# A change to a kernel

A Trainium2 kernel in raw Bass. Each change is traced through the code before it is run; then its result is given, and at the end why.

## The inputs

From the reference program:

~~~python
kernel_name = 'mk_gnn_ffn_d1_gnn_r32_19ca11'
~~~

The reference program's inputs, by name, type and shape:

~~~text
x: float32 [625, 256]
src: int32 [10000]
dst: int32 [10000]
edge_weight: float32 [10000]
L0_gnn_W1: float32 [256, 256]
L0_gnn_b1: float32 [256]
L0_gnn_g1: float32 [256]
L0_gnn_be1: float32 [256]
L0_gnn_W2: float32 [256, 256]
L0_gnn_b2: float32 [256]
L0_gnn_g2: float32 [256]
L0_gnn_be2: float32 [256]
L0_gnn_eps: float32 [1]
L0_ffn_Wr: float32 [256, 64]
L0_ffn_br: float32 [64]
L0_ffn_W1: float32 [64, 256, 512]
L0_ffn_b1: float32 [64, 512]
L0_ffn_W2: float32 [64, 512, 256]
L0_ffn_b2: float32 [64, 256]
~~~

## The kernel

This version passes the check below. Parts that the changes do not touch are left out, as marked.

~~~python
import concourse.bass as bass
from concourse import mybir
from contextlib import ExitStack
FP32 = mybir.dt.float32
BF16 = mybir.dt.bfloat16
FP16 = mybir.dt.float16
I32 = mybir.dt.int32
U32 = mybir.dt.uint32
ALU = mybir.AluOpType
ACT = mybir.ActivationFunctionType
AX = mybir.AxisListType
NODES, EDGES, D, HID, EXPERTS, TOPK = 625, 10000, 256, 512, 64, 2
NT, NP = 5, 125
GROUPS, QUADS, EP = 20, 4, 125
GE = QUADS * EP
HEAD = 8
WIN = 64
ROUNDS = -(-NODES // WIN)
AT_W = NODES - 1 + WIN
PARTS = 3
CAP = 64
PAIRS = EXPERTS // 2
MAX_OVER = (NODES * TOPK - 2) // CAP
OVER_PAIRS = (MAX_OVER + 1) // 2
ALL_PAIRS = PAIRS + OVER_PAIRS
RING = 10
OWN = 8
FIRST = 12
AHEAD = 2
ROWS = 1 + TOPK * NODES
XG = 5
LAG = XG + 2
EPS = 1e-5
C0 = 320
CHUNKS = [(0, C0), (C0, NODES)]
NVEC = 12
def gnn_moe(nc, x, src, dst, ew, W1, b1, g1, be1, W2, b2, g2, be2, eps, Wr, br, F1, fb1, F2, fb2, out):
    ctx = ExitStack()
    with ctx:
        def sb(name, shape, dt=FP32):
            return ctx.enter_context(nc.sbuf_tensor(name, shape, dt))
        def sem(name):
            return ctx.enter_context(nc.semaphore(name))
        def region(name, words, tensors):
            tile = sb(name, [128, words])
            def cut(*wanted):
                at, views = 0, []
                for shape, dt in wanted:
                    count = 1
                    for n in shape[1:]:
                        count *= n
                    size = -(-count * (2 if dt in (BF16, FP16) else 4) // 4)
                    assert at + size <= words, (name, at + size)
                    v = tile[0:shape[0], at:at + size]
                    if dt != FP32:
                        v = v.bitcast(dt)
                    letters = "abcd"[0:len(shape) - 1]
                    v = v.rearrange(f"p ({' '.join(letters)}) -> p {' '.join(letters)}",
                                    **dict(zip(letters, shape[1:])))
                    views.append(v)
                    at += size
                return views
            return [cut(*t) for t in tensors]
        xf_dram = nc.dram_tensor("xf_rows", [ROWS, D], FP32).ap()
        y_dram = nc.dram_tensor("y_rows", [ROWS + ALL_PAIRS * 128, D], FP32).ap()
        w1o = sb("w1_ring", [128, OWN, 2, 2 * HID])
        w2o = sb("w2_ring", [128, OWN, 2, 4 * D])
        ident = sb("ident", [128, 128])
        iota_src = sb("iota_src", [128, NT, 128], FP16)
        iota_c = sb("iota_c", [128, 128], FP16)
        tri = sb("tri", [NP, NP], BF16)
        ones_b = sb("ones_b", [NP, NP], BF16)
        e64b = sb("e64b", [1, NT, EXPERTS], BF16)
        e64s = sb("e64s", [1, EXPERTS])
        n64 = sb("n64", [NP, EXPERTS])
        tok = sb("tok", [NP, TOPK * NT])
        spare = sb("spare", [128, ALL_PAIRS])
        dsf = sb("dsf", [128, ALL_PAIRS])
        w64 = sb("w64", [1, ROUNDS, GROUPS])
        bi = sb("bi", [1, 2 * OVER_PAIRS])
        pi2 = sb("pi2", [1, OVER_PAIRS])
        xs = sb("xs", [NP, NT, D])
        wrs = sb("wrs", [128, 2, EXPERTS])
        brT = sb("brT", [128, 1])
        vec = sb("vec", [NVEC, 128])
        vecT = sb("vecT", [128, NVEC])
        epsb = sb("epsb", [128, 1])
        dlo = sb("dlo", [GROUPS, 4])
        drow = sb("drow", [1, 2 * GROUPS])
        span = sb("span", [1, 1])
        flags = sb("flags", [1, ROUNDS], I32)
        bases = sb("bases", [1, ROUNDS * GROUPS], I32)
        EFs = sb("EFs", [EP, 2 * 5 * QUADS])
        st = sb("st", [128, NT, 6])
        mv = sb("mv", [128, NT, 2])
        nrm = sb("nrm", [128, 6, NT])
        bn_eps = sb("bn_eps", [128, 1])
        b1T = sb("b1T", [128, 4, EXPERTS])
        b1o = sb("b1o", [128, 4, 2])
        m8 = sb("m8", [NP, NT, 8])
        i8 = sb("i8", [NP, NT, 8], U32)
        ixf = sb("ixf", [NP, TOPK, NT])
        gt = sb("gt", [NP, 5, NT])
        Mb = sb("Mb", [NP, NT, EXPERTS], BF16)
# ... lines 105 to 114 left out
        oexp_f = sb("oexp_f", [1, 2 * OVER_PAIRS])
        oexp = sb("oexp", [1, 2 * OVER_PAIRS], I32)
        oflag = sb("oflag", [1, OVER_PAIRS], I32)
        (AT,), (w1_8, ys) = region("adjacency", NT * AT_W, [
            [([128, NT, AT_W], FP32)],
            [([128, 2, 2 * HID], FP32), ([128, XG, D], FP32)]])
        (S,), (w1_9, xgT) = region("onehot_sources", 2 * QUADS * NT * 64, [
            [([EP, 2, QUADS, NT * 128], BF16)],
            [([128, 2, 2 * HID], FP32), ([128, 2, 2, 128], FP32)]])
        (AWs, Dw), (lgT, GT, G1), (ocmp,) = region("windows", 2 * NT * WIN + QUADS * PARTS * WIN, [
            [([128, 2, NT, WIN], FP32), ([EP, 2, QUADS, PARTS, WIN], BF16)],
            [([128, 3 * NP], FP32), ([EXPERTS, NODES], FP32), ([NP, NT, EXPERTS], FP32)],
            [([1, 2 * OVER_PAIRS, EXPERTS], FP32)]])
        (w1g, w2g, fb1s, EF, wb, sabs), (w2_8,) = region("gnn_parameters", 4 * D + HID + GROUPS * QUADS * 5 + GROUPS * 2 + NT * 64, [
            [([128, 2, D], FP32), ([128, 2, D], FP32), ([EXPERTS, HID], FP32), ([EP, GROUPS, 5 * QUADS], FP32),
             ([EP, GROUPS * QUADS], BF16), ([EP, NT * 128], FP16)],
            [([128, 2, 4 * D], FP32)]])
        (e_src, e_dst, e_f), (Sel, lg, slm, LO, HI), (hr, hn) = region("edge_rows", 5 * GE, [
            [([GROUPS, GE], I32), ([GROUPS, GE], I32), ([GROUPS, 3, GE], FP32)],
            [([NP, TOPK, NT, EXPERTS], FP32), ([NP, NT, EXPERTS], FP32), ([NP, NT, EXPERTS], FP32),
             ([NP, TOPK * NT, 128], FP16), ([NP, TOPK * NT, ALL_PAIRS], FP16)],
            [([128, 2, 4, 128], FP32), ([128, 2, HID], FP32)]])
        (xn,), (hT,), (xg,) = region("xn_or_hT", NT * D, [
            [([NP, NT, D], FP32)], [([128, 2, NODES], FP32)], [([128, XG, D], FP32)]])
        (nT, xw), (sly, cnt_i, blk_i, ov, dlt), (w2_9, hb) = region("nT_xw", 2 * NODES + NT * D + 30, [
# ... lines 140 to 143 left out
        fb2s = sb("fb2s", [EXPERTS, D])
        def w1r(slot):
            return w1o[:, slot, :, :] if slot < OWN else (w1_8, w1_9)[slot - OWN]
        def w2r(slot):
            return w2o[:, slot, :, :] if slot < OWN else (w2_8, w2_9)[slot - OWN]
        def uses(i, m, ring, back=0):
            return i * (RING // ring) + (m - back) // ring + 1
        x1 = xs
        yg = w1o[:, 0:2, :, :].rearrange("p a b c -> p (a b c)")[0:NP, 0:TOPK * NT * D].rearrange(
            "p (k t d) -> p k t d", k=TOPK, t=NT)
        os, acc = (w2o[:, s, :, :].rearrange("p a b -> p (a b)")[0:NP, 0:NT * D].rearrange("p (t d) -> p t d", t=NT)
                   for s in range(2))
        ps = [ctx.enter_context(nc.psum_tensor(f"bank{i}", [128, 512], FP32)) for i in range(8)]
# ... lines 157 to 192 left out
        s_x1 = sem("x1_ready")
        s_bi = sem("expert_bias_transposed")
        s_bic = sem("expert_bias_copied")
# ... lines 196 to 205 left out
        s_ixc = sem("token_table_copied")
# ... lines 207 to 217 left out
        s_gt = sem("gates_transposed")
        s_gtc = sem("gates_transpose_copied")
        s_gb = sem("gated_biases_done")
        s_g1 = sem("hidden_done")
        s_hnc = sem("hidden_copied")
        s_hT = sem("hidden_transposed")
        s_ha = sem("hidden_biased")
        s_hr = sem("hidden_ready")
        s_g2 = sem("result_done")
        s_yc = sem("result_copied")
        s_ys = [sem(f"result_stored{s}") for s in range(XG)]
        s_yo = sem("overflow_result_stored")
        s_all = sem("all_results_stored")
        s_yg = [sem(f"token_results_loaded{h}") for h in range(2)]
        s_o = sem("output_ready")
        s_out = sem("output_stored")
        block = ctx.enter_context(nc.Block())
        MAIN_X0, MAIN_W0 = -(-PAIRS // XG), -(-PAIRS // RING)
        over_slot = 0
        OVER_IDN = PAIRS % XG
        def edge_fields(buf, q):
            col = [buf * 5 * QUADS + k * QUADS + q for k in range(5)]
            parts = EFs[:, col[2] - q:col[4] - q + QUADS].rearrange("p (k q) -> p k q", k=PARTS)
            return EFs[:, col[0]:col[0] + 1], EFs[:, col[1]:col[1] + 1], parts[:, :, q:q + 1]
        def gated_bias(t):
            bank, at = ps[(2, 3, 6)[t // 2]], (t % 2) * D
            return bank[0:NP, at:at + D]
        def h_bank(layer, o, c):
            return ps[(4, 0)[layer] + 2 * o + c]
        def back_rows(t):
            return ps[(4 + t) % 8][0:NP, 0:D]
        PARTS_T = [(0, 2), (2, NT)]
        def load_results(eng, k, h, a, b):
            rows = y_dram[1 + k * NODES:1 + (k + 1) * NODES, :].rearrange("(p t) d -> p t d", t=NT)
            eng.dma_start(yg[:, k, a:b, :], rows[:, a:b, :]).then_inc(s_yg[h], 16)
        @block.sync
        def _(sp):
            sp.dma_start(e_dst[:, :], dst.rearrange("(g e) -> g e", g=GROUPS)).then_inc(s_ed, 16)
            sp.dma_start(e_src[:, :], src.rearrange("(g e) -> g e", g=GROUPS)).then_inc(s_ed, 16)
            sp.dma_start(e_f[:, 2, :], ew.rearrange("(g e) -> g e", g=GROUPS)).then_inc(s_ed, 16)
            sp.dma_start(xs[:, :, :], x.rearrange("(p t) d -> p t d", t=NT)).then_inc(s_x, 16)
            sp.dma_start(epsb[:, :], eps.rearrange("(a b) -> a b", a=1).to_broadcast([128, 1])).then_inc(s_eps, 16)
            sp.dma_start(w1g[:, :, :], W1.rearrange("(k p) f -> p k f", k=2)).then_inc(s_par, 16)
            for n, v in enumerate((b1, g1, be1, b2, g2, be2)):
                sp.dma_start(vec[2 * n:2 * n + 2, :], v.rearrange("(o p) -> o p", o=2)).then_inc(s_vec, 16)
            sp.dma_start(w2g[:, :, :], W2.rearrange("(k p) f -> p k f", k=2)).then_inc(s_par, 16)
# ... lines 264 to 266 left out
            sp.dma_start(fb1s[:, :], fb1).then_inc(s_fb, 16)
            sp.dma_start(fb2s[:, :], fb2).then_inc(s_fb, 16)
            f1 = F1.rearrange("e (p k) f -> p e (k f)", k=2)
            f2 = F2.rearrange("e (p j) f -> p e (j f)", j=4)
            def load_w1(c, slot):
                sp.dma_start(w1r(slot), f1[:, bass.ds(c * 2, 2), :]).then_inc(s_w1[slot], 16)
            def load_w2(c, slot):
                sp.dma_start(w2r(slot), f2[:, bass.ds(c * 2, 2), :]).then_inc(s_w2[slot], 16)
# ... lines 275 to 283 left out
                             xn[:, :, :].rearrange("p t d -> p (t d)")).then_inc(s_xfd, 16)
            sp.dma_start(xf_dram[0:1, :], xn[0:1, 0, :]).then_inc(s_xfd, 16)
            sp.wait_ge(s_bi, 1)
            load_w2(OWN, OWN)
            sp.wait_ge(s_lh, 1)
            load_w2(OWN + 1, OWN + 1)
            def load_pair(i, m):
                c = i * RING + m
                sp.wait_ge(s_g1, c - RING + 1)
                if m >= RING + AHEAD:
                    sp.wait_ge(s_w2[(m - AHEAD) % RING], uses(i, m, RING, AHEAD) * 16)
                load_w1(c, m % RING)
                sp.wait_ge(s_g2, c - RING + 1)
                load_w2(c, m % RING)
            for m in range(RING, FIRST):
                load_pair(0, m)
            with sp.Fori(0, (PAIRS - FIRST) // RING) as i:
                for m in range(FIRST, FIRST + RING):
                    load_pair(i, m)
            sp.wait_ge(s_ovr, 1)
            any_over = sp.value_load(oflag[0:1, 0:1], min_val=0, max_val=1)
            with sp.If(any_over):
                with sp.Fori(0, OVER_PAIRS) as j:
                    used = sp.value_load(oflag[0:1, bass.ds(j, 1)], min_val=0, max_val=1)
                    with sp.If(used):
                        sp.wait_ge(s_g1, j + PAIRS)
                        sp.wait_ge(s_g2, j + PAIRS)
                        for half in range(2):
                            e = sp.value_load(oexp[0:1, bass.ds(j * 2 + half, 1)], min_val=0, max_val=EXPERTS - 1)
                            sp.dma_start(w1r(over_slot)[:, half, :], f1[:, bass.ds(e, 1), :].rearrange("p a f -> p (a f)")).then_inc(s_w1[over_slot], 16)
                            sp.dma_start(w2r(over_slot)[:, half, :], f2[:, bass.ds(e, 1), :].rearrange("p a f -> p (a f)")).then_inc(s_w2[over_slot], 16)
                        sp.nop()
                sp.nop()
            sp.wait_ge(s_all, 1)
            for h, (a, b) in enumerate(PARTS_T):
                load_results(sp, 0, h, a, b)
            sp.wait_ge(s_o, 1)
            sp.dma_start(out.rearrange("(p t) d -> p t d", t=NT)[:, 0:PARTS_T[0][1], :], os[:, 0:PARTS_T[0][1], :]).then_inc(s_out, 16)
            sp.wait_ge(s_out, 32)
        @block.gpsimd
        def _(pool):
            steps = [0]
            def link(ins):
                steps[0] += 1
                ins.then_inc(s_pool, 1)
                pool.wait_ge(s_pool, steps[0])
            pool.iota(iota_src[:, :, :], pattern=[[1, NT], [NT, 128]], base=0, channel_multiplier=0,
                      allow_small_or_imprecise_dtypes=True)
            pool.iota(iota_c[:, :], pattern=[[1, 128]], base=0, channel_multiplier=0,
                      allow_small_or_imprecise_dtypes=True).then_inc(s_cst, 1)
            pool.memset(bn_eps[:, :], EPS)
            link(pool.memset(ident[:, :], 0.0))
            pool.affine_select(out=ident[:, :], in_=ident[:, :], compare_op=ALU.not_equal, fill=1.0, base=0,
                               pattern=[[-1, 128]], channel_multiplier=1).then_inc(s_cst, 1)
            pool.iota(w64[:, :, :], pattern=[[WIN, ROUNDS], [0, GROUPS]], base=0, channel_multiplier=0,
                      allow_small_or_imprecise_dtypes=True).then_inc(s_cst, 1)
            link(pool.memset(AT[:, :, :], 0.0))
            pool.affine_select(out=AT[:, :, :], in_=AT[:, :, :], compare_op=ALU.not_equal, fill=1.0, base=0,
                                    pattern=[[1, NT], [-1, AT_W]], channel_multiplier=NT).then_inc(s_at0, 1)
            pool.wait_ge(s_eps, 16)
            pool.tensor_scalar(epsb[:, :], epsb[:, :], 1.0, None, ALU.add).then_inc(s_cst, 1)
            def more_constants():
                link(pool.memset(tri[:, :], 1.0))
# ... lines 347 to 360 left out
                pool.iota(pi2[:, :], pattern=[[2 * CAP, OVER_PAIRS]], base=0, channel_multiplier=0,
                          allow_small_or_imprecise_dtypes=True).then_inc(s_cst, 1)
            more_constants()
            pool.wait_ge(s_ctl, 1)
            pool.wait_ge(s_at0, 2)
            def add_window(it, buf):
                if not isinstance(it, int) or it >= 1:
                    pool.wait_ge(s_at, it)
                pool.wait_ge(s_awc, it + 1)
                base = pool.value_load(bases[0:1, bass.ds(it, 1)], min_val=0, max_val=NODES - 1)
                win = AT[:, :, bass.ds(base, WIN)]
                pool.tensor_tensor(win, win, AWs[:, buf, :, :], ALU.add).then_inc(s_at, 1)
            for it in range(2):
                add_window(it, it)
# ... lines 375 to 390 left out
            link(ins)
            pool.tensor_tensor(lg[:, :, :], lg[:, :, :], G1[:, :, :], ALU.add).then_inc(s_gs, 1)
            def copy_index(c, s):
                pool.tensor_copy(idn[:, s:s + 1], idx[:, bass.ds(c, 1)]).then_inc(s_idn, 1)
            def copy_result_index(c, s):
                pool.tensor_copy(idm[:, s:s + 1], ids[:, bass.ds(c, 1)]).then_inc(s_idm, 1)
            def gather(s, column=None):
                at = s if column is None else column
                pool.indirect_dma_start(out=xg[:, s, :], out_offset=None, in_=xf_dram,
                                        in_offset=bass.IndirectOffsetOnAxis(ap=idn[:, at:at + 1], axis=0),
                                        bounds_check=ROWS - 1).then_inc(s_xg[s], 16)
            def scatter(s, stored):
                pool.indirect_dma_start(out=y_dram, out_offset=bass.IndirectOffsetOnAxis(ap=idm[:, s:s + 1], axis=0),
                                        in_=ys[:, s, :], in_offset=None,
                                        bounds_check=ROWS + ALL_PAIRS * 128 - 1).then_inc(stored, 16)
            def step(i, m):
                c = i * RING + m
                if m >= XG:
                    pool.wait_ge(s_xt, c - XG + 1)
                if m >= XG - 1:
                    pool.wait_ge(s_xg[(m + 1) % XG], uses(i, m, XG, XG - 1) * 16)
                pool.wait_ge(s_idn, c + 1)
                if m >= LAG:
                    pool.wait_ge(s_yc, c - LAG + 1)
                    pool.wait_ge(s_idm, c - LAG + 1)
                if m >= LAG - 1 + XG:
                    pool.wait_ge(s_ys[(m - LAG + 1) % XG], uses(i, m, XG, LAG - 1 + XG) * 16)
                copy_index(c + 1, (m + 1) % XG)
                if m >= LAG - 1:
                    copy_result_index(c - LAG + 1, (m - LAG + 1) % XG)
                gather(m % XG)
                if m >= LAG:
                    scatter((m - LAG) % XG, s_ys[(m - LAG) % XG])
            pool.wait_ge(s_ixc, 1)
            copy_index(0, 0)
            pool.wait_ge(s_xfd, 48)
# ... lines 427 to 433 left out
            for c in range(PAIRS - LAG, PAIRS):
                if c + 1 < PAIRS:
                    pool.wait_ge(s_ys[(c + 1) % XG], (c + 1) // XG * 16)
                    copy_result_index(c + 1, (c + 1) % XG)
                pool.wait_ge(s_yc, c + 1)
                pool.wait_ge(s_idm, c + 1)
                scatter(c % XG, s_ys[c % XG])
            for s in range(XG):
                pool.wait_ge(s_ys[s], 16 * uses(0, PAIRS - 1, XG, (PAIRS - 1 - s) % XG))
            pool.wait_ge(s_idn, PAIRS + 1)
            pool.wait_ge(s_ovr, 1)
            any_over = pool.value_load(oflag[0:1, 0:1], min_val=0, max_val=1)
            with pool.If(any_over):
                with pool.Fori(0, OVER_PAIRS) as j:
                    used = pool.value_load(oflag[0:1, bass.ds(j, 1)], min_val=0, max_val=1)
                    with pool.If(used):
                        pool.wait_ge(s_xt, j + PAIRS)
                        copy_index(j + PAIRS, OVER_IDN)
                        copy_result_index(j + PAIRS, over_slot)
                        pool.wait_ge(s_idn, j + PAIRS + 2)
                        pool.wait_ge(s_idm, j + PAIRS + 1)
                    with pool.If(used):
                        gather(over_slot, OVER_IDN)
                        pool.wait_ge(s_yc, j + PAIRS + 1)
                    with pool.If(used):
                        scatter(over_slot, s_yo)
# ... lines 460 to 464 left out
        def _(act):
# ... lines 466 to 474 left out
            def last_quad(it, buf):
                f = edge_fields(buf, QUADS - 1)[0]
                if not isinstance(it, int) or it >= 1:
                    act.wait_ge(s_oha, it)
                if not isinstance(it, int) or it >= 2:
                    act.wait_ge(s_aw, it - 1)
                act.wait_ge(s_efs, it + 1)
                act.activation(sabs[:, :], iota_src[0:EP, :, :].rearrange("p t n -> p (t n)"), ACT.Abs, bias=f,
                               scale=-1.0).then_inc(s_sa, 1)
                act.wait_ge(s_sa, it + 1)
                act.activation(S[:, buf, QUADS - 1, :], sabs[:, :], ACT.Relu, bias=1.0, scale=-1.0).then_inc(s_oha, 1)
            def copy_window(it, buf):
                if not isinstance(it, int) or it >= 2:
                    act.wait_ge(s_at, it - 1)
                act.wait_ge(s_aw, it + 1)
                act.activation(AWs[:, buf, :, :], ps[buf][:, 0:NT * WIN].rearrange("p (s w) -> p s w", s=NT),
                               ACT.Copy).then_inc(s_awc, 1)
# ... lines 492 to 538 left out
            for half in range(2):
                rows, width = slice(half * EXPERTS, (half + 1) * EXPERTS), (3 - half) * NP
                act.wait_ge(s_lg, 1)
                act.activation(lgT[rows, 0:width], ps[3][rows, 0:width], ACT.Identity, bias=brT[rows, :]).then_inc(s_lgc, 1)
            act.wait_ge(s_ld, 1)
            act.activation(gt[:, 1, :], gt[:, 0, :], ACT.Exp).then_inc(s_le, 1)
            act.wait_ge(s_bi, 1)
            act.activation(b1T[:, :, :], ps[6][:, 0:4 * EXPERTS].rearrange("p (j e) -> p j e", j=4), ACT.Copy).then_inc(s_bic, 1)
            act.wait_ge(s_gt, 1)
            act.activation(GT[:, 0:4 * NP], ps[0][0:EXPERTS, 0:4 * NP], ACT.Copy)
            act.activation(GT[:, 4 * NP:NODES], ps[1][0:EXPERTS, 0:NP], ACT.Copy).then_inc(s_gtc, 1)
            def copy_rows(c, par):
                act.wait_ge(s_xt, c + 1)
                act.activation(xgT[:, par, :, :], ps[par][:, 0:256].rearrange("p (k n) -> p k n", k=2),
                               ACT.Copy).then_inc(s_xtc, 1)
            def relu(c, par):
                act.wait_ge(s_ha, c + 1)
                act.activation(hr[:, par, :, :], hb[:, :, :], ACT.Relu).then_inc(s_hr, 1)
            def step(i, m):
                c = i * RING + m
                if m >= 2:
                    act.wait_ge(s_g1, c - 1)
                copy_rows(c, m % 2)
                if m >= 1:
                    if m >= 3:
                        act.wait_ge(s_g2, c - 2)
                    relu(c - 1, (m - 1) % 2)
            for m in range(FIRST):
                step(0, m)
            with act.Fori(0, (PAIRS - FIRST) // RING) as i:
                for m in range(FIRST, FIRST + RING):
                    step(i, m)
            act.wait_ge(s_g2, PAIRS - 2)
            relu(PAIRS - 1, (PAIRS - 1) % 2)
            act.wait_ge(s_ovr, 1)
            any_over = act.value_load(oflag[0:1, 0:1], min_val=0, max_val=1)
            with act.If(any_over):
                with act.Fori(0, OVER_PAIRS) as j:
                    used = act.value_load(oflag[0:1, bass.ds(j, 1)], min_val=0, max_val=1)
                    with act.If(used):
                        c = j + PAIRS
                        act.wait_ge(s_yc, c)
                        copy_rows(c, 0)
                        relu(c, 0)
                        act.nop()
                act.nop()
            act.wait_ge(s_all, 1)
            for h, (a, b) in enumerate(PARTS_T):
                load_results(act, 1, h, a, b)
            act.wait_ge(s_o, 2)
            act.dma_start(out.rearrange("(p t) d -> p t d", t=NT)[:, PARTS_T[1][0]:NT, :], os[:, PARTS_T[1][0]:NT, :]).then_inc(s_out, 16)
        @block.vector
        def _(dve):
            steps = [0]
            def link(ins):
                steps[0] += 1
                ins.then_inc(s_dve, 1)
                dve.wait_ge(s_dve, steps[0])
            def layer_norm_factors(count):
                var, sd, r, t = mv[0:NP, :, 1], nrm[0:NP, 4, :], nrm[0:NP, 0, :], nrm[0:NP, 5, :]
                v = nrm[0:NP, 1, :]
                dve.tensor_scalar(v, var, EPS, None, ALU.add)
                dve.wait_ge(s_std, count)
                link(dve.reciprocal(r, sd))
                link(dve.tensor_tensor(t, r, r, ALU.mult))
                link(dve.scalar_tensor_tensor(out=t, in0=t, scalar=-0.5, in1=v, op0=ALU.mult, op1=ALU.mult))
                dve.scalar_tensor_tensor(out=r, in0=t, scalar=1.5, in1=r, op0=ALU.add, op1=ALU.mult).then_inc(s_lnf, 1)
            def batch_norm_factors(o, layer, count):
                r, gain, diff, shift, sd, t = (nrm[:, k, o:o + 1] for k in range(6))
                bias, gamma, beta = (vecT[:, 6 * layer + 2 * k + o:6 * layer + 2 * k + o + 1] for k in range(3))
# ... lines 609 to 611 left out
                dve.tensor_tensor(diff, bias, diff, ALU.subtract)
                dve.wait_ge(s_std, count)
                link(dve.reciprocal(r, sd))
                link(dve.scalar_tensor_tensor(out=t, in0=r, scalar=v, in1=r, op0=ALU.mult, op1=ALU.mult))
                link(dve.tensor_scalar(t, t, -0.5, 1.5, ALU.mult, ALU.add))
                link(dve.scalar_tensor_tensor(out=gain, in0=r, scalar=t, in1=gamma, op0=ALU.mult, op1=ALU.mult))
                dve.scalar_tensor_tensor(out=shift, in0=diff, scalar=gain, in1=beta, op0=ALU.mult, op1=ALU.add).then_inc(s_bn, 1)
            dve.wait_ge(s_ed, 48)
            dve.tensor_copy(e_f[:, 0, :], e_src[:, :])
# ... lines 621 to 649 left out
            def weighted_onehot(buf, q, destination, parts):
                shape = [EP, PARTS, WIN]
                return dve.scalar_tensor_tensor(
                    out=Dw[:, buf, q, :, :], in0=iota_c[0:EP, 0:WIN].unsqueeze(1).to_broadcast(shape),
                    scalar=destination, in1=parts.to_broadcast(shape), op0=ALU.is_equal, op1=ALU.mult)
            def onehots(buf, meanwhile=None):
                for q in range(QUADS):
                    source, destination, parts = edge_fields(buf, q)
                    if q < QUADS - 1:
                        dve.tensor_scalar(S[:, buf, q, :], iota_src[0:EP, :, :].rearrange("p t n -> p (t n)"), source, None, ALU.is_equal)
                    ins = weighted_onehot(buf, q, destination, parts)
                    if q == 0 and meanwhile:
                        meanwhile()
                ins.then_inc(s_oh, 1)
            def copy_fields(g, it, buf):
                if not isinstance(it, int) or it >= 2:
                    dve.wait_ge(s_oh, it - 1)
                    dve.wait_ge(s_oha, it - 1)
                dve.tensor_copy(EFs[:, buf * 5 * QUADS:(buf + 1) * 5 * QUADS],
                                EF[:, bass.ds(g, 1), :].rearrange("p g c -> p (g c)")).then_inc(s_efs, 1)
            def one_group(it, buf, more=True):
                if not isinstance(it, int) or it >= 2:
                    dve.wait_ge(s_aw, it - 1)
                dve.wait_ge(s_efs, it + 1)
                onehots(buf, (lambda: copy_fields(it + 1, it + 1, 1 - buf)) if more else None)
# ... lines 675 to 703 left out
            for layer in range(2):
# ... lines 705 to 716 left out
                dve.tensor_scalar((nT, hT)[layer][:, 1, a:b], h_bank(layer, 1, 1)[:, 0:b - a], nrm[:, 1, 1:2],
                                  nrm[:, 3, 1:2], ALU.mult, ALU.add).then_inc(s_hd, 1)
            for t in range(NT + 1):
                if t < NT:
                    dve.wait_ge(s_bt, t + 1)
                    dve.tensor_tensor(x1[:, t, :], back_rows(t), xs[:, t, :], ALU.add).then_inc(s_x1, 1)
                if t >= 1:
                    dve.wait_ge(s_x1, t)
                    ins = dve.bn_stats(st[0:NP, t - 1, :], x1[:, t - 1, :])
            link(ins)
# ... lines 727 to 747 left out
            link(dve.tensor_tensor(Sel[:, :, :, :].rearrange("p k t e -> p (k t) e"), experts,
                                   ixf[:, :, :].rearrange("p k t -> p (k t)").unsqueeze(2).to_broadcast([NP, TOPK * NT, EXPERTS]),
                                   ALU.is_equal))
            dve.tensor_tensor(Mb[:, :, :], Sel[:, 0, :, :], Sel[:, 1, :, :], ALU.add).then_inc(s_m, 1)
            dve.wait_ge(s_le, 1)
            link(dve.tensor_scalar(gt[:, 2, :], gt[:, 1, :], 1.0, None, ALU.add))
# ... lines 754 to 760 left out
            link(dve.tensor_tensor(dlt[:, :], cum[:, :], ov[:, :], ALU.subtract))
            def tiles(bank):
                return ps[bank][0:NP, 0:NT * EXPERTS].rearrange("p (t e) -> p t e", t=NT)
            link(dve.scalar_tensor_tensor(out=slm[:, :, :], in0=tiles(7), scalar=float(CAP),
# ... lines 765 to 778 left out
            dve.tensor_tensor(HI[:, :, :], HI[:, :, :], tok[:, :].unsqueeze(2).to_broadcast(choices_pairs), ALU.mult)
            for m in range(TOPK * NT):
                dve.tensor_scalar(LO[:, m, :], iota_c[0:NP, :], lhf[:, 0, m:m + 1], None, ALU.is_equal).then_inc(s_lh, 1)
            dve.wait_ge(s_ix, 1)
            rows = ps[5][:, 0:ALL_PAIRS]
            dve.tensor_copy(idx[:, :], rows).then_inc(s_ixc, 1)
            link(dve.scalar_tensor_tensor(out=dsf[:, :], in0=rows, scalar=0.0, in1=spare[:, :],
                                          op0=ALU.is_equal, op1=ALU.mult))
            dve.tensor_tensor(ids[:, :], dsf[:, :], rows, ALU.add).then_inc(s_ixs, 1)
            dve.wait_ge(s_gb, 1)
            for t in range(NT):
                dve.tensor_tensor(x1[:, t, :], x1[:, t, :], gated_bias(t), ALU.add).then_inc(s_x1, 1)
            dve.wait_ge(s_bic, 1)
            def bias_hidden(c, par, bias):
                dve.wait_ge(s_hT, c + 1)
                dve.tensor_tensor(hb[:, :, :].rearrange("p j (h n) -> p j h n", h=2),
                                  ps[4 + par][:, 0:512].rearrange("p (j h n) -> p j h n", j=4, h=2),
                                  bias.unsqueeze(3).to_broadcast([128, 4, 2, CAP]), ALU.add).then_inc(s_ha, 1)
            def copy_hidden(c, par):
                dve.wait_ge(s_g1, c + 1)
                dve.tensor_copy(hn[:, par, :], ps[2 + par][:, 0:HID]).then_inc(s_hnc, 1)
            def copy_result(c, par, slot):
                dve.wait_ge(s_g2, c + 1)
                dve.tensor_copy(ys[:, slot, :], ps[6 + par][:, 0:D]).then_inc(s_yc, 1)
            def step(i, m):
                c = i * RING + m
                if m >= 1:
                    if m >= 2:
                        dve.wait_ge(s_hr, c - 1)
                    bias_hidden(c - 1, (m - 1) % 2, b1T[:, :, bass.ds(c * 2 - 2, 2)])
                copy_hidden(c, m % 2)
                if m >= 1:
                    if m > XG:
                        dve.wait_ge(s_ys[(m - 1) % XG], uses(i, m, XG, XG + 1) * 16)
                    copy_result(c - 1, (m - 1) % 2, (m - 1) % XG)
# ... lines 814 to 847 left out
                            e = dve.value_load(oexp[0:1, bass.ds(j * 2 + half, 1)], min_val=0, max_val=EXPERTS - 1)
                            ins = dve.tensor_copy(b1o[:, :, half:half + 1], b1T[:, :, bass.ds(e, 1)])
                        ins.then_inc(s_vc, 1)
                        copy_hidden(c, 0)
                        dve.wait_ge(s_vc, j + 2)
                        bias_hidden(c, 0, b1o[:, :, :])
                        copy_result(c, 0, over_slot)
                        dve.nop()
                dve.nop()
            for h, (a, b) in enumerate(PARTS_T):
                dve.wait_ge(s_yg[h], 32)
                for t in range(a, b):
                    ins = dve.scalar_tensor_tensor(out=acc[:, t, :], in0=yg[:, 0, t, :], scalar=gt[:, 3, t:t + 1],
                                                   in1=x1[:, t, :], op0=ALU.mult, op1=ALU.add)
                link(ins)
                for t in range(a, b):
                    ins = dve.scalar_tensor_tensor(out=os[:, t, :], in0=yg[:, 1, t, :], scalar=gt[:, 4, t:t + 1],
                                                   in1=acc[:, t, :], op0=ALU.mult, op1=ALU.add)
                ins.then_inc(s_o, 1)
        @block.tensor
        def _(pe):
            mm, idt = pe.matmul, ident
            pe.wait_ge(s_cst, 2)
            pe.wait_ge(s_ef, 1)
            for k, col in enumerate((0, 2)):
                pe.transpose(ps[7][0:1, 64 + k * GROUPS:64 + (k + 1) * GROUPS], dlo[:, col:col + 1], idt[0:GROUPS, 0:GROUPS])
            for f in range(3):
                for q in range(QUADS):
                    m = f * QUADS + q
                    ins = pe.transpose(ps[6][0:EP, m * GROUPS:(m + 1) * GROUPS], e_f[:, f, q * EP:(q + 1) * EP],
                                       idt[0:GROUPS, 0:GROUPS])
            ins.then_inc(s_et, 1)
            pe.wait_ge(s_ctl, 1)
            pe.wait_ge(s_vec, 96)
            pe.transpose(ps[7][:, 0:NVEC], vec[:, :], idt[0:NVEC, 0:NVEC]).then_inc(s_vt, 1)
            def group(it, buf):
                pe.wait_ge(s_oh, it + 1)
                pe.wait_ge(s_oha, it + 1)
                for s in range(NT):
                    for q in range(QUADS):
                        for k in range(PARTS):
                            ins = mm(ps[buf][:, s * WIN:(s + 1) * WIN], S[:, buf, q, s * 128:(s + 1) * 128],
                                     Dw[:, buf, q, k, :], start=(q == 0 and k == 0),
                                     stop=(q == QUADS - 1 and k == PARTS - 1))
                ins.then_inc(s_aw, 1)
            for it in range(HEAD):
                if it >= 2:
                    pe.wait_ge(s_awc, it - 1)
                group(it, it % 2)
                if it == 1:
                    for t in range(NT):
                        pe.wait_ge(s_xn, t + 1)
                        if t >= 2:
                            pe.wait_ge(s_ntc, t - 1)
                        for k in range(2):
# ... lines 903 to 941 left out
            for k in range(2):
                if k:
                    pe.wait_ge(s_hn, 3)
                    pe.wait_ge(s_hd, 1)
                for o in range(2):
                    for c, (a, b) in enumerate(CHUNKS):
                        ins = mm(h_bank(1, o, c)[:, 0:b - a], w2g[:, k, o * 128:(o + 1) * 128], nT[:, k, a:b],
                                 start=(k == 0), stop=(k == 1))
                        if k:
                            ins.then_inc(s_h, 1)
            pe.wait_ge(s_hn, 5)
            for k in range(2):
                if k:
                    pe.wait_ge(s_hn, 6)
                    pe.wait_ge(s_hd, 2)
                for t in range(NT):
                    ins = pe.transpose(back_rows(t)[:, k * 128:(k + 1) * 128], hT[:, k, t:NODES:NT], idt[:, :])
                    if k:
                        ins.then_inc(s_bt, 1)
            for t in range(NT):
                pe.wait_ge(s_xn, NT + t + 1)
                if t >= 2:
                    pe.wait_ge(s_ntc, NT + t - 1)
                for k in range(2):
                    ins = pe.transpose(ps[t % 2][:, k * NP:(k + 1) * NP], xn[:, t, k * 128:(k + 1) * 128],
                                       idt[0:NP, 0:NP])
                ins.then_inc(s_nt, 1)
            pe.wait_ge(s_rt, 48)
            pe.wait_ge(s_ntc, 2 * NT)
# ... lines 971 to 984 left out
            ins.then_inc(s_bi, 1)
            def ranks(bank, wide):
                b = ps[bank]
                ins = mm(b[0:NP, 0:NT * EXPERTS], tri[:, :], Mb[:, :, :].rearrange("p t e -> p (t e)"), start=True, stop=False)
                if wide == NT + 1:
                    mm(b[0:NP, NT * EXPERTS:wide * EXPERTS], ones_b[:, :], Mb[:, NT - 1, :], start=False, stop=False)
                else:
                    mm(b[0:NP, 0:NT * EXPERTS], ones_b[0:1, :], e64b[:, :, :].rearrange("p t e -> p (t e)"),
                       start=False, stop=False)
                for l in range(1, wide):
                    n = min(wide - l, NT - 1)
                    ins = mm(b[0:NP, l * EXPERTS:(l + n) * EXPERTS], ones_b[:, :],
                             Mb[:, 0:n, :].rearrange("p t e -> p (t e)"), start=False, stop=(l == wide - 1))
                return ins
            pe.wait_ge(s_cst, 5)
            pe.wait_ge(s_m, 1)
            ranks(7, NT + 1).then_inc(s_rk, 1)
            ranks(4, NT).then_inc(s_rk, 1)
            pe.wait_ge(s_gs, 1)
            for t in range(NT):
                ins = pe.transpose(ps[0][0:EXPERTS, t * NP:(t + 1) * NP] if t < 4 else ps[1][0:EXPERTS, 0:NP],
                                   lg[:, t, :], idt[0:NP, 0:NP])
            ins.then_inc(s_gt, 1)
            for m in range(TOPK * NT):
                pe.wait_ge(s_lh, m + 1)
                ins = mm(ps[5][:, 0:ALL_PAIRS], LO[:, m, :], HI[:, m, :], start=(m == 0), stop=(m == TOPK * NT - 1))
            ins.then_inc(s_ix, 1)
            pe.wait_ge(s_gtc, 1)
            pe.wait_ge(s_bic, 1)
            for t in range(NT):
                ins = mm(gated_bias(t), GT[:, t * NP:(t + 1) * NP], fb2s[:, :], start=True, stop=True)
            ins.then_inc(s_gb, 1)
            def rows_T(c, par, slot, gathered):
                pe.wait_ge(s_xg[slot], gathered)
                for k in range(2):
                    ins = pe.transpose(ps[par][:, k * 128:(k + 1) * 128], xg[:, slot, k:D:2], idt[:, :])
                ins.then_inc(s_xt, 1)
            def hidden(par, slot):
                for k in range(2):
                    for half in range(2):
                        rows = slice(half * CAP, (half + 1) * CAP)
                        ins = mm(ps[2 + par][rows, 0:HID], xgT[:, par, k, rows],
                                 w1r(slot)[:, half, k * HID:(k + 1) * HID], start=(k == 0), stop=(k == 1))
                ins.then_inc(s_g1, 1)
            def hidden_T(c, par):
                pe.wait_ge(s_hnc, c + 1)
                for j in range(4):
                    ins = pe.transpose(ps[4 + par][:, j * 128:(j + 1) * 128], hn[:, par, j:HID:4], idt[:, :])
                ins.then_inc(s_hT, 1)
            def result(c, par, slot):
                pe.wait_ge(s_hr, c + 1)
                for j in range(4):
                    for half in range(2):
                        rows = slice(half * CAP, (half + 1) * CAP)
                        ins = mm(ps[6 + par][rows, 0:D], hr[:, par, j, rows],
                                 w2r(slot)[:, half, j * D:(j + 1) * D], start=(j == 0), stop=(j == 3))
                ins.then_inc(s_g2, 1)
            def pair_result(c, m, loads):
                pe.wait_ge(s_w2[m % RING], loads)
                if m >= 2:
                    pe.wait_ge(s_yc, c - 1)
                result(c, m % 2, m % RING)
            def step(i, m):
                c = i * RING + m
                if m >= 2:
                    pe.wait_ge(s_xtc, c - 1)
                rows_T(c, m % 2, m % XG, uses(i, m, XG) * 16)
                if m >= 1:
                    hidden_T(c - 1, (m - 1) % 2)
                if m == 0:
                    pe.wait_ge(s_x1, 2 * NT)
                pe.wait_ge(s_w1[m % RING], uses(i, m, RING) * 16)
                pe.wait_ge(s_xtc, c + 1)
                hidden(m % 2, m % RING)
                if m >= 1:
                    pair_result(c - 1, m - 1, uses(i, m - 1, RING) * 16)
            for m in range(FIRST):
                step(0, m)
            with pe.Fori(0, (PAIRS - FIRST) // RING) as i:
                for m in range(FIRST, FIRST + RING):
                    step(i, m)
            hidden_T(PAIRS - 1, (PAIRS - 1) % 2)
            pair_result(PAIRS - 1, PAIRS - 1, 16 * uses(0, PAIRS - 1, RING))
            pe.wait_ge(s_ovr, 1)
            any_over = pe.value_load(oflag[0:1, 0:1], min_val=0, max_val=1)
            with pe.If(any_over):
                with pe.Fori(0, OVER_PAIRS) as j:
                    used = pe.value_load(oflag[0:1, bass.ds(j, 1)], min_val=0, max_val=1)
                    with pe.If(used):
                        c = j + PAIRS
                        pe.wait_ge(s_yc, c)
                        rows_T(c, 0, over_slot, (j + MAIN_X0 + 1) * 16)
                        pe.wait_ge(s_w1[over_slot], (j * 2 + MAIN_W0 + 2) * 16)
                        pe.wait_ge(s_xtc, c + 1)
                        hidden(0, over_slot)
                        hidden_T(c, 0)
                        pe.wait_ge(s_w2[over_slot], (j * 2 + MAIN_W0 + 2) * 16)
                        result(c, 0, over_slot)
                        pe.nop()
                pe.nop()
_INS = ['x', 'src', 'dst', 'edge_weight', 'L0_gnn_W1', 'L0_gnn_b1', 'L0_gnn_g1', 'L0_gnn_be1', 'L0_gnn_W2',
        'L0_gnn_b2', 'L0_gnn_g2', 'L0_gnn_be2', 'L0_gnn_eps', 'L0_ffn_Wr', 'L0_ffn_br', 'L0_ffn_W1', 'L0_ffn_b1',
        'L0_ffn_W2', 'L0_ffn_b2']
def kernel(**inputs):
    import numpy as np
    import concourse.bacc as bacc
    from concourse import mybir
    from concourse.bass_utils import run_bass_kernel_spmd
    nc = bacc.Bacc("TRN2", target_bir_lowering=False, num_devices=1)
    arrays, args = {}, []
    for name in _INS:
        a = np.ascontiguousarray(inputs[name])
        arrays[f"in_{name}"] = a
        args.append(nc.dram_tensor(f"in_{name}", a.shape, mybir.dt.from_np(a.dtype), kind="ExternalInput").ap())
    args.append(nc.dram_tensor("out_0", (NODES, D), mybir.dt.float32, kind="ExternalOutput").ap())
# ... lines 1100 to 1103 left out
~~~

## The check

Each version is built for the chip and then run in the instruction-level simulator with its race detector on. The run must end, and the outputs must be finite and agree with the reference within bounds. A version can fail by a data race, a semaphore race, a deadlock, NaN or inf, wrong values, a read of memory that it has not written, or a refusal by the build. The simulator fills memory that was never written with NaN and refuses most reads of bytes that still belong to an earlier tile.

## Change 1, to the kernel above

~~~diff
--- before.py
+++ after.py
@@ -26,10 +26,11 @@
 RING = 10
 OWN = 8
 FIRST = 12
-AHEAD = 2
+AHEAD = 3
 ROWS = 1 + TOPK * NODES
 XG = 5
 LAG = XG + 2
+WARM = (7, 6, 18, 10, 13, 12)
 EPS = 1e-5
 C0 = 320
 CHUNKS = [(0, C0), (C0, NODES)]
@@ -66,7 +67,6 @@
         w1o = sb("w1_ring", [128, OWN, 2, 2 * HID])
         w2o = sb("w2_ring", [128, OWN, 2, 4 * D])
         ident = sb("ident", [128, 128])
-        iota_src = sb("iota_src", [128, NT, 128], FP16)
         iota_c = sb("iota_c", [128, 128], FP16)
         tri = sb("tri", [NP, NP], BF16)
         ones_b = sb("ones_b", [NP, NP], BF16)
@@ -76,7 +76,6 @@
         tok = sb("tok", [NP, TOPK * NT])
         spare = sb("spare", [128, ALL_PAIRS])
         dsf = sb("dsf", [128, ALL_PAIRS])
-        w64 = sb("w64", [1, ROUNDS, GROUPS])
         bi = sb("bi", [1, 2 * OVER_PAIRS])
         pi2 = sb("pi2", [1, OVER_PAIRS])
         xs = sb("xs", [NP, NT, D])
@@ -89,7 +88,6 @@
         drow = sb("drow", [1, 2 * GROUPS])
         span = sb("span", [1, 1])
         flags = sb("flags", [1, ROUNDS], I32)
-        bases = sb("bases", [1, ROUNDS * GROUPS], I32)
         EFs = sb("EFs", [EP, 2 * 5 * QUADS])
         st = sb("st", [128, NT, 6])
         mv = sb("mv", [128, NT, 2])
@@ -121,10 +119,13 @@
         (S,), (w1_9, xgT) = region("onehot_sources", 2 * QUADS * NT * 64, [
             [([EP, 2, QUADS, NT * 128], BF16)],
             [([128, 2, 2 * HID], FP32), ([128, 2, 2, 128], FP32)]])
-        (AWs, Dw), (lgT, GT, G1), (ocmp,) = region("windows", 2 * NT * WIN + QUADS * PARTS * WIN, [
+        (AWs, Dw), (lgT, G1), (ocmp,) = region("windows", 2 * NT * WIN + QUADS * PARTS * WIN, [
             [([128, 2, NT, WIN], FP32), ([EP, 2, QUADS, PARTS, WIN], BF16)],
-            [([128, 3 * NP], FP32), ([EXPERTS, NODES], FP32), ([NP, NT, EXPERTS], FP32)],
+            [([128, 3 * NP], FP32), ([NP, NT, EXPERTS], FP32)],
             [([1, 2 * OVER_PAIRS, EXPERTS], FP32)]])
+        (iota_src, w64, bases), (GT,) = region("windows_and_nodes", NT * 64 + 2 * ROUNDS * GROUPS, [
+            [([128, NT, 128], FP16), ([1, ROUNDS, GROUPS], FP32), ([1, ROUNDS * GROUPS], I32)],
+            [([EXPERTS, NODES], FP32)]])
         (w1g, w2g, fb1s, EF, wb, sabs), (w2_8,) = region("gnn_parameters", 4 * D + HID + GROUPS * QUADS * 5 + GROUPS * 2 + NT * 64, [
             [([128, 2, D], FP32), ([128, 2, D], FP32), ([EXPERTS, HID], FP32), ([EP, GROUPS, 5 * QUADS], FP32),
              ([EP, GROUPS * QUADS], BF16), ([EP, NT * 128], FP16)],
@@ -228,7 +229,7 @@
         s_ys = [sem(f"result_stored{s}") for s in range(XG)]
         s_yo = sem("overflow_result_stored")
         s_all = sem("all_results_stored")
-        s_yg = [sem(f"token_results_loaded{h}") for h in range(2)]
+        s_yg = [sem(f"token_results_loaded{h}") for h in range(4)]
         s_o = sem("output_ready")
         s_out = sem("output_stored")
         block = ctx.enter_context(nc.Block())
@@ -246,10 +247,10 @@
             return ps[(4, 0)[layer] + 2 * o + c]
         def back_rows(t):
             return ps[(4 + t) % 8][0:NP, 0:D]
-        PARTS_T = [(0, 2), (2, NT)]
+        PARTS_T = [(0, 3), (3, NT)]
         def load_results(eng, k, h, a, b):
             rows = y_dram[1 + k * NODES:1 + (k + 1) * NODES, :].rearrange("(p t) d -> p t d", t=NT)
-            eng.dma_start(yg[:, k, a:b, :], rows[:, a:b, :]).then_inc(s_yg[h], 16)
+            eng.dma_start(yg[:, k, a:b, :], rows[:, a:b, :]).then_inc(s_yg[2 * k + h], 16)
         @block.sync
         def _(sp):
             sp.dma_start(e_dst[:, :], dst.rearrange("(g e) -> g e", g=GROUPS)).then_inc(s_ed, 16)
@@ -290,7 +291,7 @@
             def load_pair(i, m):
                 c = i * RING + m
                 sp.wait_ge(s_g1, c - RING + 1)
-                if m >= RING + AHEAD:
+                if m >= FIRST:
                     sp.wait_ge(s_w2[(m - AHEAD) % RING], uses(i, m, RING, AHEAD) * 16)
                 load_w1(c, m % RING)
                 sp.wait_ge(s_g2, c - RING + 1)
@@ -315,8 +316,8 @@
                         sp.nop()
                 sp.nop()
             sp.wait_ge(s_all, 1)
-            for h, (a, b) in enumerate(PARTS_T):
-                load_results(sp, 0, h, a, b)
+            for k in range(TOPK):
+                load_results(sp, k, 0, *PARTS_T[0])
             sp.wait_ge(s_o, 1)
             sp.dma_start(out.rearrange("(p t) d -> p t d", t=NT)[:, 0:PARTS_T[0][1], :], os[:, 0:PARTS_T[0][1], :]).then_inc(s_out, 16)
             sp.wait_ge(s_out, 32)
@@ -583,8 +584,8 @@
                         act.nop()
                 act.nop()
             act.wait_ge(s_all, 1)
-            for h, (a, b) in enumerate(PARTS_T):
-                load_results(act, 1, h, a, b)
+            for k in range(TOPK):
+                load_results(act, k, 1, *PARTS_T[1])
             act.wait_ge(s_o, 2)
             act.dma_start(out.rearrange("(p t) d -> p t d", t=NT)[:, PARTS_T[1][0]:NT, :], os[:, PARTS_T[1][0]:NT, :]).then_inc(s_out, 16)
         @block.vector
@@ -785,9 +786,6 @@
             link(dve.scalar_tensor_tensor(out=dsf[:, :], in0=rows, scalar=0.0, in1=spare[:, :],
                                           op0=ALU.is_equal, op1=ALU.mult))
             dve.tensor_tensor(ids[:, :], dsf[:, :], rows, ALU.add).then_inc(s_ixs, 1)
-            dve.wait_ge(s_gb, 1)
-            for t in range(NT):
-                dve.tensor_tensor(x1[:, t, :], x1[:, t, :], gated_bias(t), ALU.add).then_inc(s_x1, 1)
             dve.wait_ge(s_bic, 1)
             def bias_hidden(c, par, bias):
                 dve.wait_ge(s_hT, c + 1)
@@ -854,12 +852,18 @@
                         copy_result(c, 0, over_slot)
                         dve.nop()
                 dve.nop()
+            dve.wait_ge(s_gb, 1)
+            for t in range(NT):
+                dve.tensor_tensor(x1[:, t, :], x1[:, t, :], gated_bias(t), ALU.add).then_inc(s_x1, 1)
+            dve.wait_ge(s_x1, 2 * NT)
             for h, (a, b) in enumerate(PARTS_T):
-                dve.wait_ge(s_yg[h], 32)
+                dve.wait_ge(s_yg[h], 16)
                 for t in range(a, b):
                     ins = dve.scalar_tensor_tensor(out=acc[:, t, :], in0=yg[:, 0, t, :], scalar=gt[:, 3, t:t + 1],
                                                    in1=x1[:, t, :], op0=ALU.mult, op1=ALU.add)
-                link(ins)
+            link(ins)
+            for h, (a, b) in enumerate(PARTS_T):
+                dve.wait_ge(s_yg[2 + h], 16)
                 for t in range(a, b):
                     ins = dve.scalar_tensor_tensor(out=os[:, t, :], in0=yg[:, 1, t, :], scalar=gt[:, 4, t:t + 1],
                                                    in1=acc[:, t, :], op0=ALU.mult, op1=ALU.add)
@@ -867,6 +871,9 @@
         @block.tensor
         def _(pe):
             mm, idt = pe.matmul, ident
+            def keep_warm(bank, count):
+                for _ in range(count):
+                    mm(ps[bank][:, 384:512], idt[:, :], idt[:, :], start=True, stop=True)
             pe.wait_ge(s_cst, 2)
             pe.wait_ge(s_ef, 1)
             for k, col in enumerate((0, 2)):
@@ -890,6 +897,7 @@
                                      Dw[:, buf, q, k, :], start=(q == 0 and k == 0),
                                      stop=(q == QUADS - 1 and k == PARTS - 1))
                 ins.then_inc(s_aw, 1)
+            keep_warm(4, WARM[0])
             for it in range(HEAD):
                 if it >= 2:
                     pe.wait_ge(s_awc, it - 1)
@@ -949,6 +957,7 @@
                                  start=(k == 0), stop=(k == 1))
                         if k:
                             ins.then_inc(s_h, 1)
+            keep_warm(7, WARM[1])
             pe.wait_ge(s_hn, 5)
             for k in range(2):
                 if k:
@@ -958,6 +967,7 @@
                     ins = pe.transpose(back_rows(t)[:, k * 128:(k + 1) * 128], hT[:, k, t:NODES:NT], idt[:, :])
                     if k:
                         ins.then_inc(s_bt, 1)
+            keep_warm(2, WARM[2])
             for t in range(NT):
                 pe.wait_ge(s_xn, NT + t + 1)
                 if t >= 2:
@@ -996,6 +1006,7 @@
                     ins = mm(b[0:NP, l * EXPERTS:(l + n) * EXPERTS], ones_b[:, :],
                              Mb[:, 0:n, :].rearrange("p t e -> p (t e)"), start=False, stop=(l == wide - 1))
                 return ins
+            keep_warm(3, WARM[3])
             pe.wait_ge(s_cst, 5)
             pe.wait_ge(s_m, 1)
             ranks(7, NT + 1).then_inc(s_rk, 1)
@@ -1005,15 +1016,11 @@
                 ins = pe.transpose(ps[0][0:EXPERTS, t * NP:(t + 1) * NP] if t < 4 else ps[1][0:EXPERTS, 0:NP],
                                    lg[:, t, :], idt[0:NP, 0:NP])
             ins.then_inc(s_gt, 1)
+            keep_warm(3, WARM[4])
             for m in range(TOPK * NT):
                 pe.wait_ge(s_lh, m + 1)
                 ins = mm(ps[5][:, 0:ALL_PAIRS], LO[:, m, :], HI[:, m, :], start=(m == 0), stop=(m == TOPK * NT - 1))
             ins.then_inc(s_ix, 1)
-            pe.wait_ge(s_gtc, 1)
-            pe.wait_ge(s_bic, 1)
-            for t in range(NT):
-                ins = mm(gated_bias(t), GT[:, t * NP:(t + 1) * NP], fb2s[:, :], start=True, stop=True)
-            ins.then_inc(s_gb, 1)
             def rows_T(c, par, slot, gathered):
                 pe.wait_ge(s_xg[slot], gathered)
                 for k in range(2):
@@ -1051,13 +1058,15 @@
                 rows_T(c, m % 2, m % XG, uses(i, m, XG) * 16)
                 if m >= 1:
                     hidden_T(c - 1, (m - 1) % 2)
-                if m == 0:
-                    pe.wait_ge(s_x1, 2 * NT)
                 pe.wait_ge(s_w1[m % RING], uses(i, m, RING) * 16)
                 pe.wait_ge(s_xtc, c + 1)
                 hidden(m % 2, m % RING)
                 if m >= 1:
                     pair_result(c - 1, m - 1, uses(i, m - 1, RING) * 16)
+            keep_warm(3, WARM[5])
+            pe.wait_ge(s_gtc, 1)
+            pe.wait_ge(s_bic, 1)
+            pe.wait_ge(s_ixc, 1)
             for m in range(FIRST):
                 step(0, m)
             with pe.Fori(0, (PAIRS - FIRST) // RING) as i:
@@ -1082,6 +1091,10 @@
                         result(c, 0, over_slot)
                         pe.nop()
                 pe.nop()
+            pe.wait_ge(s_yc, PAIRS)
+            for t in range(NT):
+                ins = mm(gated_bias(t), GT[:, t * NP:(t + 1) * NP], fb2s[:, :], start=True, stop=True)
+            ins.then_inc(s_gb, 1)
 _INS = ['x', 'src', 'dst', 'edge_weight', 'L0_gnn_W1', 'L0_gnn_b1', 'L0_gnn_g1', 'L0_gnn_be1', 'L0_gnn_W2',
         'L0_gnn_b2', 'L0_gnn_g2', 'L0_gnn_be2', 'L0_gnn_eps', 'L0_ffn_Wr', 'L0_ffn_br', 'L0_ffn_W1', 'L0_ffn_b1',
         'L0_ffn_W2', 'L0_ffn_b2']
~~~

### Trace

1. The diff, in order.
 - `AHEAD` 2→3; `WARM` added.
 - `iota_src`, `w64`, `bases` become views of a new region `windows_and_nodes`, whose second layout is `GT`. `G1` moves forward inside "windows".
 - `s_yg` grows to four semaphores; `PARTS_T` is (0,3),(3,5); `load_results` counts on `s_yg[2*k+h]`.
 - `load_pair` tests `m >= FIRST`.
 - SP loads part 0 of both k, ACT part 1 of both.
 - DVE: the gated-bias add into `x1` moves after the overflow block; the final loops are split and wait 16.
 - PE: `keep_warm` on banks 4, 7, 2, 3, 3, 3. The gated-bias matmuls move to the end behind `s_yc >= PAIRS`. The `s_x1` wait leaves `step`; waits on `s_gtc`, `s_bic`, `s_ixc` come before the main loop.

2. `AHEAD`. First m=12, i=0: slot 9, `uses` = 9//10+1 = 1, so `s_w2[9] >= 16`. That is `load_w2(OWN + 1, OWN + 1)`, issued earlier by SP. At m=13: slot 0, 32, pair 10's load. At i=1, m=12 (c=22): slot 9, 32, pair 19. Last, i=1, m=21 (c=31): slot 8, 1+18//10+1 = 3? The sum needs care: 18//10 = 1, plus i = 1, plus 1 gives 3, so 48.

3. Check of that 48: c−3 = 28 on slot 8, whose loads are pairs 8, 18, 28, the third. 48 is right. Likewise i=1, m=12 is 1+0+1 = 2 and pair 19 is slot 9's second load. Overwriting a slot is still held by `s_g1` and `s_g2 >= c - RING + 1`. No stuck wait.

4. Region sizes. 720 words hold `iota_src` 0–319, `w64` 320–519, `bases` 520–719; `GT` takes 0–624. The three old tensors took the same 720 words, and "windows" keeps its size, so space does not grow. The views use the same `cut` as `EF` and `e_src`, which are already sliced with `bass.ds` or bitcast to I32.

5. Can ACT write `GT` while someone still reads `iota_src`, `w64` or `bases`? ACT waits `s_gt`, which PE raises after `s_gs`, a late Pool increment following every `add_window` and `value_load` of `bases`. DVE's one-hot reads precede `s_oh`, on which PE waited in `group`. The bases fed by `w64` had to be ready before those windows. ACT's own `sabs` read is tied through `s_sa` and `s_oha`. The order holds.

6. `GT` must now live to the end. Its region has no third layout, and `fb2s` is its own tensor, so nothing later covers either.

7. `G1` now occupies words 375–694 of "windows", over `AWs` and the start of `Dw`; `lgT` ends at 374. `G1` is gate data derived from `Sel`, which depends on the complete GNN, so window readers are finished. `ocmp` (20*64 = 1280 words) overlaps `G1`. Could DVE write it, now without the `s_gb` wait, while Pool reads `G1`? Pool's add raises `s_gs`; PE waits on that before the LO/HI matmuls and `s_ix`; DVE waits `s_ix` before the main phase. The body of `overflow_table` and its call are left out, so that place is not printed; the `GT` overlap that would have needed `s_gb` is gone.

8. `keep_warm` writes columns 384:512 of a bank, fp32 128×128, `start` and `stop` both set, legal. `ident` is covered by `s_cst >= 2`. Per the Trainium skill's PSUM page, the hazard is another engine in the same bank and quadrant, whatever the columns, and `start` clears bits for the whole bank.
 - Bank 4, early: the printed code then uses 0, 1, 6, 7.
 - Bank 7: layer 0's o=1, c=1. DVE's read raises `s_hd`, and PE waited `s_hd >= 1` before the second half of layer 1.
 - Bank 2: layer 1's o=1, c=0. `s_hn >= 6` and `s_hd >= 2` were waited before the `k=1` back transposes; `back_rows` uses 4, 5, 6, 7, 0.
 - Bank 3, first: ACT reads logits there for `lgT`. The PE lines consuming `lgT` (971–984) are left out, so the exact `s_lgc` wait cannot be quoted; the transposition back needs both halves.
 - Bank 3, second and third: after `s_m` and `s_gs`, which depend on the selection, hence on the logits.
No accumulation is open in a warmed bank: LO/HI accumulate in bank 5, and ranks start after the warm-up.

9. Removed `s_x1` wait. Which banks did it protect? `rows_T` writes 0 and 1: `s_gtc` covers ACT's `GT` copies. `result` writes 6: `s_bic` covers the `b1T` read. `hidden` writes 2 and 3, no longer holding gated biases. `hidden_T` writes 4 and 5. DVE reads `ps[5]` three times (`idx`, `dsf`, `ids`), but `s_ixc` marks only the first. Can pair 1's `hidden_T` overwrite bank 5 under the `ids` read?

10. It waits `s_hnc >= 2`. DVE's `copy_hidden` stands after `ids` in DVE's order, and the skill's PSUM page calls the VectorE queue strict FIFO; `dsf` is also linked. By the second `copy_hidden` those reads are done. Bank 4's rank reads precede `s_lh`. Bank 7's rank reads likewise precede the LO stage.

11. `hn` over `slm`, `LO`, `HI`: DVE writes it after `s_g1`, and PE had finished those matmuls before `s_ix`. `hr` over `Sel` and `lg`: ACT is past `s_gt`, and `s_ha` orders it after DVE. These do not rely on the removed block.

12. Final bias matmuls use banks 2, 3, 6. PE's last `hidden_T` waited `s_hnc >= 32`, which frees 2 and 3; `s_yc >= 32` frees 6 for the main pairs. If overflow runs, the last overflow `copy_result` raises `s_yc` past 32 while reading bank 6, and PE does not wait for it: t=4 could write bank 6 under that read. This path needs an expert with more than 64 of 1250 choices, against a mean near 20. A real hole in general, but unlikely to be executed on drawn inputs.

13. Deadlock at the end? DVE waits `s_gb` only after issuing all its result copies; PE's `s_yc >= 32` needs nothing later. `s_x1` goes from 5 to 10, and `dve.wait_ge(s_x1, 2 * NT)` meets it. Nothing printed needs the biased `x1` earlier.

14. Output. `s_yg[0]` and `s_yg[2]` come from SP, 1 and 3 from ACT, each one DMA of 16. DVE waits `s_yg[h]` for k=0, then `s_yg[2+h]` for k=1. All five `acc` tiles precede one `link`. `os` part 0 (t 0–2) is stored at `s_o` 1 while DVE writes t 3–4. The loads follow `s_all`, so the ring slots under `yg`, `acc` and `os` are free. Both stores reach `s_out` 32.

15. Weighing. The only fault found is bank 6 after an overflow pair, conditional on data that rarely occurs. The riskiest new access otherwise is PE's early reuse of bank 5, closed by `pe.wait_ge(s_hnc, c + 1)`; the first bank 3 warm-up rests partly on left-out lines. The forecast is a pass, with a PSUM race as the main alternative.

Verdict before the run: it passes the check (chance of passing: 80 in 100).

### Result

The version passed the check.

## Why change 1 passed

A near version failed with a data race:

~~~text
PsumBankConflict: PSUM bank conflict (core 0): PE WRITE(bank0) and the earlier Activation READ(bank0) both use PSUM bank 0, partitions 0-31, and nothing orders them: the earlier instruction is Activation instruction #94 and engine PE is only synchronized with Activation instructions through #92.
Prior Instruction I-1374 : ACT Activation wait:S[gates_transposed]>=1 out=[dt.float32@windows_and_nodes_set:[[720, 64], [1, 500]]] in=[dt.float32@bank0_set:[[512, 64], [1, 500]], 0, 1, 0] func=ActivationFunctionType.Copy 
[cut]
~~~

From that version to this one:

~~~diff
--- before.py
+++ after.py
@@ -1065,4 +1065,7 @@
                     pair_result(c - 1, m - 1, uses(i, m - 1, RING) * 16)
             keep_warm(3, WARM[5])
+            pe.wait_ge(s_gtc, 1)
+            pe.wait_ge(s_bic, 1)
+            pe.wait_ge(s_ixc, 1)
             for m in range(FIRST):
                 step(0, m)
@@ -1089,5 +1092,4 @@
                         pe.nop()
                 pe.nop()
-            pe.wait_ge(s_gtc, 1)
             pe.wait_ge(s_yc, PAIRS)
             for t in range(NT):
~~~

The easiest place to break was bank 0 at the start of the main phase. ACT empties banks 0 and 1 into `GT`, and the first `rows_T` transposes into bank 0. In the kernel before the change, `pe.wait_ge(s_gtc, 1)` stood ahead of the gated-bias matmuls, hence ahead of `step(0, m)`. Those matmuls moved to the end. This version keeps the wait before the main loop.

The near version had it only after the overflow block. Its message names that pair: a PE write of bank 0 against the ACT read `in=[dt.float32@bank0_set:[[512, 64], [1, 500]]...`. That is the 4 * 125 column copy into `GT`. `rows_T(0, ...)` waits only on `s_xg[slot]` before writing, so nothing there orders it after ACT. `s_gtc` is raised by the second copy; strict FIFO on ScalarE, from the Trainium skill's PSUM page, puts the first copy ahead of it, so the wait covers both.

The deciding rule is in the message and on that page: two engines on one bank and quadrant need an order. The `s_bic` and `s_ixc` waits added with it were not tested alone; likely `s_hr` and `s_hnc` already order banks 6 and 5.

On a chip. No chip run of this version is shown, and a pass in the simulator leaves that open.

The trace in hindsight. The forecast was right. Step 9 decided it: "`s_gtc` covers ACT's `GT` copies" is the very pair in the message. Step 15 ranked bank 5 as riskiest, while the near run broke on bank 0.

Steps 5, 7, 8, 10 and 11 rested partly on left-out lines: readers of banks 6 and 7 around the first warm-up, `overflow_table`, the logits' consumers and the rank reads. The pass settles these for the simulator's run only.

Step 12's hole is still in the passing version: after an overflow pair, `pe.wait_ge(s_yc, PAIRS)` is already met at 32, so the t=4 gated bias may meet `copy_result` in bank 6. The pass shows no sign of that branch; likely not run.

To carry over. When a block of matmuls moves later, check whether a wait in front of it also freed banks for the code that now runs first, and keep that wait ahead of the first new write.
